# A change to a kernel

A Trainium2 kernel in raw Bass. Each change is traced through the code before it is run; then its result is given, and at the end why.

## The inputs

From the reference program:

~~~python
kernel_name = 'mk_gnn_preln_d1_gnn_r8_89997f'
_drawn_inputs = setup_inputs
def setup_inputs(seed: int=0):
    np.random.seed(seed)
    _w = jnp.asarray
    def _rec_inputs():
        import jax
        import jax.numpy as jnp
        _gk = jax.random.key(seed)
        x = -0.0009044 + 1 * jax.random.normal(jax.random.fold_in(_gk, 1), (12500, 32), jnp.float32)
        _s = jax.random.randint(jax.random.fold_in(_gk, 2), (200000,), 0, 12500, jnp.int32)
        _d = jax.random.randint(jax.random.fold_in(_gk, 3), (200000,), 0, 12500, jnp.int32)
        _loop = jnp.arange(12500, dtype=jnp.int32)
        src = jnp.concatenate([_s, _d, _loop])
        dst = jnp.concatenate([_d, _s, _loop])
        _o = jnp.argsort(dst, stable=True)
        src = src[_o]
        dst = dst[_o]
        edge_attr_32 = 0.000196303 + 1.00016 * jax.random.normal(jax.random.fold_in(_gk, 11), (412500, 32), jnp.float32)
        return (x, src, dst, edge_attr_32)
    x, src, dst, edge_attr_32 = _rec_inputs()
    def _L0_gnn_setup():
        import jax, jax.numpy as jnp
        import numpy as np
        N_NODES = 6250
        N_EDGES = 100000
        X_DIM = 32
        E_DIM = 32
        HID = 64
        OUT = 32
        key = jax.random.key(seed)
        ks = jax.random.split(key, 6)
        x = jax.random.normal(ks[0], (N_NODES, X_DIM), dtype=jnp.float32)
        edge_index = jax.random.randint(ks[1], (2, N_EDGES), 0, N_NODES, dtype=jnp.int64)
        edge_attr = jax.random.normal(ks[2], (N_EDGES, E_DIM), dtype=jnp.float32)
        in_dim = 2 * X_DIM + E_DIM
        W1 = jax.random.normal(ks[3], (in_dim, HID), dtype=jnp.float32) * (1.0 / np.sqrt(in_dim))
        b1 = jnp.zeros((HID,), dtype=jnp.float32)
        W2 = jax.random.normal(ks[4], (HID, OUT), dtype=jnp.float32) * (1.0 / np.sqrt(HID))
        b2 = jnp.zeros((OUT,), dtype=jnp.float32)
        return {'x': x, 'edge_index': edge_index, 'edge_attr': edge_attr, 'W1': W1, 'b1': b1, 'W2': W2, 'b2': b2}
    _L0_gnn_all = _L0_gnn_setup()
    _L0_gnn_in = {k: v for k, v in _L0_gnn_all.items() if k in ('W1', 'b1', 'W2', 'b2')}
    del _L0_gnn_all
    return {'x': x, 'src': src, 'dst': dst, 'edge_attr_32': edge_attr_32, 'L0_gnn_W1': _L0_gnn_in['W1'], 'L0_gnn_b1': _L0_gnn_in['b1'], 'L0_gnn_W2': _L0_gnn_in['W2'], 'L0_gnn_b2': _L0_gnn_in['b2']}
def setup_inputs(seed=0):
    import zlib
    import numpy as np
    out = dict(_drawn_inputs(seed))
    spreads = {'L0_gnn_b1': (0.0, 0.1), 'L0_gnn_b2': (0.0, 0.1)}
    factors = {}
    for name, (base, spread) in spreads.items():
        noise = np.random.default_rng([zlib.crc32(name.encode()), seed]).standard_normal(out[name].shape)
        drawn = base * np.exp(spread * noise) if base else spread * noise
        out[name] = jnp.asarray(drawn.astype(out[name].dtype))
    for name, factor in factors.items():
        out[name] = (out[name] * factor).astype(out[name].dtype)
    return out
~~~

## The kernel

This version passes the check below. Parts that the changes do not touch are left out, as marked.

~~~python
from contextlib import ExitStack
import concourse.bass as bass
from concourse import mybir
F32 = mybir.dt.float32
F32R = mybir.dt.float32r
F16 = mybir.dt.float16
BF16 = mybir.dt.bfloat16
I32 = mybir.dt.int32
U32 = mybir.dt.uint32
ALU = mybir.AluOpType
ACT = mybir.ActivationFunctionType
AX = mybir.AxisListType
P = 128
Q = 4
COLS = 8
CE = P * COLS
RING = 8
PRE = 3
LAG = 2
AHEAD = 4
MIX = P
GROUP = 8
KEYS = 4
WIN = 64
ANY = P * Q
OUT_PART = 28
EPS = 1e-5
def gnn_layer(nc, x, src, dst, edge_attr, W1, b1, W2, b2, out):
    N, D = x.shape
    E = src.shape[0]
    HID = W1.shape[1]
    C = -(-E // CE)
    LAST = E - CE
    T = -(-N // P)
    TAIL = N - (T - 1) * P
    TG = -(-T // Q)
    NB = -(-C // P)
    NP_ROWS = T * P + WIN
    BATCHES = (C - PRE) // 2
    CLASSES = -(-T // GROUP)
    ONE_TILE = T - GROUP * (CLASSES - 1) <= Q
    assert ONE_TILE
    assert D == 32 and HID == 64 and W2.shape[1] == D and (C - PRE) % RING == 0
    FULLP = N // T
    REST = N - FULLP * T
    assert FULLP < P
    h_dram = nc.dram_tensor("h_rows", (N, D), F32, kind="Internal").ap()
    term_dram = nc.dram_tensor("term_rows", (NP_ROWS, HID), F32, kind="Internal").ap()
    loc_dram = nc.dram_tensor("loc_rows", (C, CE), BF16, kind="Internal").ap()
    keep_dram = nc.dram_tensor("keep_rows", (C, CE), BF16, kind="Internal").ap()
    end_dram = nc.dram_tensor("end_rows", (C, CE), BF16, kind="Internal").ap()
    key_dram = nc.dram_tensor("key_rows", (PRE + 2 * BATCHES + 2, 2 * MIX), F16, kind="Internal").ap()
    def rows_of(b):
        return min(P, C - b * P)
    ctx = ExitStack()
    with ctx:
        def sb(name, shape, dt=F32):
            return ctx.enter_context(nc.sbuf_tensor(name, shape, dt))
        def pb(name, shape=(P, 4 * P)):
            return ctx.enter_context(nc.psum_tensor(name, list(shape), F32))
        def sem(name):
            return ctx.enter_context(nc.semaphore(name))
        best = sb("best", [P, NP_ROWS])
        h_win = sb("h_win", [P, Q * TG, D])
        hot = sb("hot", [P, CLASSES, 2 * MIX], F32R)
        table = [sb(f"table{n}", [P, Q * TG, D], F32R) for n in range(2)]
        masked = sb("masked", [P, 2, 2 * MIX])
        key_ring = sb("key_ring", [P, KEYS, 2, 2, MIX], F16)
        firsts = sb("firsts", [1, C], I32)
        feat = sb("feat", [P, RING, COLS, 2 * D])
# ... lines 71 to 82 left out
        zeros = sb("zeros", [WIN, HID])
# ... lines 84 to 90 left out
        w1_rep = sb("w1_rep", [P, HID])
# ... lines 92 to 101 left out
        any_dst_h = sb("any_dst_h", [P, Q, P])
# ... lines 103 to 111 left out
        at = T * HID
# ... lines 113 to 117 left out
            "p (a e) -> p a e", a=2) for n in range(2))
        keep_stage = keep_ring[:].rearrange("p (a q) e -> p a q e", a=2)
        key_part = [z.bitcast(I32).rearrange("p (b e) -> p b e", b=NB)
                    for z in (any_dst_h[:].rearrange("p b c -> p (b c)"), masked[:].rearrange("p t e -> p (t e)"))]
        key_stage = key_ring[:].rearrange("p k c a e -> p (k c a e)")[:, 0:NB * 2 * MIX].rearrange(
            "p (b a e) -> p b a e", b=NB, a=2)
        cent = best[:, 0:T * D].rearrange("p (t d) -> p t d", d=D)
# ... lines 125 to 133 left out
        ps_hid = pb("ps_hid")
# ... lines 135 to 149 left out
        PIECES = [(0, FULLP // 16 * 16), (FULLP // 16 * 16, FULLP)]
# ... lines 151 to 160 left out
        S = {n: sem(n) for n in s_names.split()}
# ... lines 162 to 174 left out
        NPART = FULLP + 1
        part = Q * -(-TG // 4)
        h_parts = [(a, min(a + part, T)) for a in range(0, T, part)]
        out_parts = [(a, min(a + OUT_PART, T)) for a in range(0, T, OUT_PART)]
        PER_HALF = [16 * (sum(z > a for a, z in PIECES) + (REST > t0)) for t0, _ in halves]
        EVEN = sum(PER_HALF)
        attr = edge_attr.rearrange("e f -> (e f)")
        NBD = 4 + 2 + 2 + 3 * Q
        AUX = 16 * 5
        def known(s):
            return isinstance(s, int)
        def later(i, n):
            return not known(i) or n > 0
        def steps(eng, step, after={}):
            for v in range(PRE):
                step(0, v)
                if v in after:
                    after[v]()
            with eng.Fori(0, (C - PRE) // RING) as i:
                for u in range(RING):
                    step(i, PRE + u)
        def got(slot, turn):
            per = 16 * (COLS - 1)
            return 16 * COLS + turn * per if slot < PRE else turn * per + per
        def any_steps(eng, any_step):
            with eng.Fori(0, E // ANY) as c:
                any_step(c, c * ANY)
            any_step(E // ANY, E - ANY)
# ... lines 203 to 213 left out
        def win_dmas(dma, dram, tile, to_dram, t0, t1, done):
            full = min(t1, T - 1)
            d = dram[t0 * P:full * P, :].rearrange("(t p) d -> p t d", p=P)
            s_ = tile[:, t0:full, :]
            (dma(d, s_) if to_dram else dma(s_, d)).then_inc(done, 16)
            if t1 == T:
                d = dram[(T - 1) * P:N, :]
                s_ = tile[0:TAIL, T - 1, :]
                (dma(d, s_) if to_dram else dma(s_, d)).then_inc(done, 16)
        def node_terms(eng, copy, par):
            groups = list(range(par, TG, 2))
            def take_turned(n):
                eng.wait_ge(s_ht_turned[par], n + 1)
                if n >= 2:
                    eng.wait_ge(s_term_made[par], n - 1)
                copy(turned_h[par][:, n % 2, :], ps_made[par][:, 0:P]).then_inc(s_ht_out[par], 1)
            take_turned(0)
            for n, g in enumerate(groups):
                if n + 1 < len(groups):
                    take_turned(n + 1)
                eng.wait_ge(s_term_made[par], n + 1)
                z = min(Q * g + Q, T)
                copy(term_stage[:, Q * g:z, :],
                     ps_made[par][:, 2 * P:4 * P].rearrange("p (t k) -> p t k", t=Q)[:, 0:z - Q * g, :]
                     ).then_inc(s_term_out[par], 1)
        block = ctx.enter_context(nc.Block())
        @block.sync
        def _(sp):
# ... lines 242 to 245 left out
            def load_idx(at, slot):
                sp.dma_start(idx_ring[:, slot, :].rearrange("p (b q) -> p b q", b=2),
                             src[at:at + CE].rearrange("(b p q) -> p b q", b=2, q=Q)
                             if known(at) else src[bass.ds(at, CE)].rearrange("(b p q) -> p b q", b=2, q=Q)
                             ).then_inc(s_idx[slot], 16)
            def load_key(row, slot):
                sp.dma_start(key_ring[:, slot, :, :, :].rearrange("p c a e -> p (c a e)"),
                             key_dram[bass.ds(row, 2), :].rearrange("(o c) e -> o (c e)", o=1)
                             .broadcast_to([P, 4 * MIX])).then_inc(s_key[slot], 16)
            def load_aux(s, slot):
                first = sp.value_load(firsts[0:1, bass.ds(s, 1)], min_val=0, max_val=N - 1)
                sp.dma_start(loc_ring[:, slot, :],
                             loc_dram[bass.ds(s, 1), :].rearrange("a (r e) -> (a r) e", r=2).unsqueeze(1)
                             .broadcast_to([2, WIN, ANY])).then_inc(s_aux[slot], 16)
                for b in range(2):
                    sp.dma_start(term_ring[HID * b:HID * b + HID, slot, HID * b:HID * b + HID],
                                 term_dram[bass.ds(first, WIN), :]).then_inc(s_aux[slot], 16)
                sp.dma_start(keep_ring[:, slot, :],
                             keep_dram[bass.ds(s, 1), :].rearrange("a (q c) -> (a q) c", q=Q).unsqueeze(1)
                             .broadcast_to([Q, D, 2 * P])).then_inc(s_aux[slot], 16)
                sp.dma_start(end_ring[:, slot, :], end_dram[bass.ds(s, 1), :].rearrange("a (p k) -> (a p) k", p=P)
                             ).then_inc(s_aux[slot], 16)
# ... lines 268 to 295 left out
            for b in range(NB):
# ... lines 297 to 301 left out
                sp.dma_start(end_dram[b * P:b * P + r, :], end_stage[0:r, b % 2, :]).then_inc(s_staged_out[b % 2], 16)
                sp.wait_ge(S["loc_staged"], b + 1)
                sp.dma_start(loc_dram[b * P:b * P + r, :], loc_stage[0:r, b % 2, :]).then_inc(s_staged_out[b % 2], 16)
            sp.wait_ge(S["key_staged"], 1)
            for b in range(NB):
                r = rows_of(b)
                sp.dma_start(key_dram[b * P:b * P + r, :], key_stage[0:r, b, :, :].rearrange("r a e -> r (a e)")
                             ).then_inc(S["key_stored"], 16)
            sp.wait_ge(S["zeros_ready"], 1)
            sp.dma_start(key_dram[C:C + 2, :].rearrange("c (p k) -> (c p) k", k=32), zeros[0:16, 0:16].bitcast(F16)
                         ).then_inc(S["key_stored"], 16)
            sp.dma_start(term_dram[T * P:NP_ROWS, :], zeros[:]).then_inc(S["term_stored"], 16)
            for a, z in h_parts:
                groups = -(-z // Q)
                sp.wait_ge(s_term_out[0], (groups + 1) // 2)
                sp.wait_ge(s_term_out[1], groups // 2)
                sp.dma_start(term_dram[a * P:z * P, :].rearrange("(t p) k -> p t k", p=P),
                             term_stage[:, a:z, :]).then_inc(S["term_stored"], 16)
            sp.wait_ge(S["key_stored"], 16 * (NB + 1))
            for m in range(KEYS):
                load_key(PRE + 2 * m, m)
            sp.wait_ge(S["firsts_in"], 32)
            sp.wait_ge(S["blocks_ready"], 3)
            for n in range(2):
                sp.wait_ge(s_staged_out[n], 48 * ((NB + 1 - n) // 2))
            sp.wait_ge(S["term_stored"], 16 * (1 + len(h_parts)))
            for s in range(RING - LAG):
                load_aux(s, s)
            def step(s, slot, at):
                sp.wait_ge(S["feat_turned"], s - (RING - 1))
                load_idx(at, slot)
                if not known(s) or s - LAG >= RING:
                    sp.wait_ge(S["pick_ready"], s - (LAG + RING - 1))
                load_aux(s - LAG, (slot - LAG) % RING)
            def next_key(i, n):
                sp.wait_ge(S["mask_done"], i * 8 + 2 * (n - KEYS + 2))
                load_key(i * 8 + (PRE + 2 * n), n % KEYS)
            ahead = RING + 4
            turns = (C - 1 - ahead) // RING
            for s in range(RING, ahead):
# ... lines 342 to 353 left out
                sp.wait_ge(S["pick_ready"], s - (RING - 1))
                load_aux(s, s % RING)
            next_key(0, BATCHES)
            sp.wait_ge(S["feat_turned"], C)
            win_dmas(sp.dma_start, x, x_win, False, 0, T, S["x_win_in"])
            sp.wait_ge(S["best_done"], C)
            sp.wait_ge(S["flag_ready"], 1)
            with sp.If(sp.value_load(flag[0:1, 0:1], min_val=0, max_val=1)):
                def any_step(c, at):
                    sp.wait_ge(S["any_done"], c + 1)
                    sp.dma_start(feat[:, 0, 0:Q, D:2 * D],
                                 attr[bass.ds(at * D, ANY * D)].rearrange("(p q k) -> p q k", p=P, q=Q)
                                 ).then_inc(S["any_in"], 16)
                    for n, vec in enumerate((src, dst)):
                        sp.dma_start(any_idx[:, n, :], vec[bass.ds(at, ANY)].rearrange("(p q) -> p q", q=Q)
                                     ).then_inc(S["any_in"], 16)
                    sp.dma_start(any_dst, dst[bass.ds(at, ANY)].rearrange("(a e) -> a e", a=1)
                                 ).then_inc(S["any_in"], 16)
# ... lines 372 to 377 left out
        def _(pool):
# ... lines 379 to 398 left out
            def step(i, v):
                slot = v % RING
                pool.wait_ge(s_idx[slot], (i + v // RING) * 16 + 16)
                pool.sem_inc(S["chunk_begun"], 1)
                for k in range(COLS):
                    if k != Q - 1 or (known(i) and v < PRE):
                        nc.gpsimd.indirect_dma_start(
                            feat[:, slot, k, 0:D], None, h_dram,
                            bass.IndirectOffsetOnAxis(ap=idx_ring[:, slot, k:k + 1].bitcast(U32), axis=0),
                        ).then_inc(s_gather[slot], 16)
            steps(pool, step)
            pool.wait_ge(S["flag_ready"], 1)
            with pool.If(pool.value_load(flag[0:1, 0:1], min_val=0, max_val=1)):
                def any_step(c, at):
                    pool.wait_ge(S["any_in"], c * 64 + 64)
                    pool.sem_inc(S["any_gather_begun"], 1)
                    for q in range(Q):
                        for n, to in enumerate((feat[:, 0, q, 0:D], any_dst_h[:, 0, D * q:D * q + D])):
                            nc.gpsimd.indirect_dma_start(
                                to, None, h_dram,
                                bass.IndirectOffsetOnAxis(ap=any_idx[:, n, q:q + 1].bitcast(U32), axis=0),
                            ).then_inc(s_any_gather[q], 16)
                any_steps(pool, any_step)
        @block.tensor
        def _(pe):
# ... lines 424 to 444 left out
            def turn_features(i, v):
                slot, turn = v % RING, i + v // RING
                pe.wait_ge(s_gather[slot], got(slot, turn))
                pe.wait_ge(S["attr_set"], i * RING + v + 1)
                if later(i, v):
                    pe.wait_ge(S["feat_t_ready"], i * RING + v)
                for c in range(4):
                    to = 2 * P * (c % 2) + P * (c // 2)
                    mm = pe.transpose(ps_feat[:, to:to + P],
                                      feat[:, slot, 2 * c:2 * c + 2, :].rearrange("p a k -> p (a k)"), ident[:])
                mm.then_inc(S["feat_turned"], 1)
            def first_layer(i, v):
                slot, two = v % RING, v % 2
                pe.wait_ge(S["feat_t_ready"], i * RING + v + 1)
                if later(i, v):
                    pe.wait_ge(S["hid_ready"], i * RING + v)
                pe.matmul(ps_hid[:], w1_blk[:], feat_t[:, two, :], start=True, stop=False, skip_group_check=True)
                if not known(i) or v >= PRE:
                    m, part = i * 4 + (v - PRE) // 2, (v - PRE) % 2
                    pe.wait_ge(S["mask_done"], m * 2 + 4)
                    for t in range(2):
                        pe.matmul(ps_hid[HID:P, 2 * P:3 * P], w1_rep[:], masked[:, t, MIX * part:MIX * part + MIX],
                                  start=False, stop=False, skip_group_check=True)
                pe.wait_ge(S["edge_hot_ready"], i * RING + v + 1)
                pe.wait_ge(s_aux[slot], (i + v // RING) * AUX + AUX)
                pe.matmul(ps_hid[:], term_ring[:, slot, :], edge_hot[:, two, :, :].rearrange("p b c -> p (b c)"),
                          start=False, stop=True, skip_group_check=True).then_inc(S["hid_sum"], 1)
            def second_layer(i, v):
                two = v % 2
                pe.wait_ge(S["hid_ready"], i * RING + v + 1)
                if later(i, v):
                    pe.wait_ge(S["val_ready"], i * RING + v)
                for r in range(2):
                    mm = pe.matmul(val_sums[HID * r:HID * r + HID, :], w2_blk[:],
                                   hidden[:, two, r, :, :].rearrange("p b n -> p (b n)"), start=True, stop=True,
                                   skip_group_check=True)
                mm.then_inc(S["val_sum"], 1)
            def turn_ends(i, v):
                two = v % 2
                pe.wait_ge(S["run_ready"], i * RING + v + 1)
                if later(i, v):
                    pe.wait_ge(S["ends_split"], i * RING + v)
                for b in range(2):
                    mm = pe.transpose(ps_ends[:, P * b:P * b + P], running[:, two, b, :], ident[:])
                mm.then_inc(S["ends_turned"], 1)
            def pick_ends(i, v):
                two = v % 2
                pe.wait_ge(S["ends_split"], i * RING + v + 1)
                pe.wait_ge(S["end_hot_ready"], i * RING + v + 1)
                if later(i, v):
                    pe.wait_ge(S["best_done"], i * RING + v)
                for b in range(2):
                    for half in range(2):
                        mm = pe.matmul(ps_pick, ends[half][:, two, b, :],
                                       end_hot[:, two, Q * b:Q * b + Q, :].rearrange("p q n -> p (q n)"),
                                       start=(b == 0 and half == 0), stop=(b == 1 and half == 1))
                mm.then_inc(S["pick_ready"], 1)
            def select(m, classes):
                for c in classes:
                    if c == 0:
                        pe.wait_ge(S["mask_done"], m * 2 + 2)
                    pe.wait_ge(S["hot_ready"], m * CLASSES + (c + 1))
                    for t in range(1 if c == CLASSES - 1 else 2):
                        last = CLASSES - 1 if t == 0 else CLASSES - 2
                        for half in range(2):
                            at = GROUP * c + Q * t
                            mm = pe.matmul(row_sums[t], table[half][:, at:at + Q, :].rearrange("p t d -> p (t d)"),
                                           hot[:, c, :], start=(c == 0 and t == 0 and half == 0),
                                           stop=(c == last and half == 1), skip_group_check=True)
                    mm.then_inc(S["hot_used"], 1)
            GAPS = (((0, 1), (2,), (3, 4), (5,), (6,)), ((7, 8), (9, 10), (11, 12), (), ()))
            def step(i, v):
                if not known(i) or v == PRE - 1:
                    gaps = GAPS[(v - PRE + 1) % 2]
                    m = i * 4 + (v - PRE + 1) // 2
                else:
                    gaps = ((),) * 5
                    m = 0
                if later(i, v):
                    first_layer(i, v - 1)
                select(m, gaps[0])
                if later(i, v - 1):
                    turn_ends(i, v - 2)
                select(m, gaps[1])
                turn_features(i, v)
                select(m, gaps[2])
                if later(i, v):
                    second_layer(i, v - 1)
                select(m, gaps[3])
                if later(i, v - 1):
                    pick_ends(i, v - 2)
                select(m, gaps[4])
            def turn_worst():
                pe.wait_ge(S["worst_ready"], 1)
                pe.transpose(ps_flag[0:1, :], worst[:], ident[:]).then_inc(S["flag_turned"], 1)
            for par in range(2):
                pe.wait_ge(s_term_out[par], (TG + 1 - par) // 2)
            def begin_mixed():
                turn_worst()
                pe.wait_ge(S["low_ready"], 1)
                pe.wait_ge(S["flag_ready"], 1)
            def clear_mixed():
                pe.wait_ge(S["cols_cleared"], RING)
            steps(pe, step, {1: begin_mixed, PRE - 1: clear_mixed})
            first_layer(0, C - 1)
            turn_ends(0, C - 2)
            second_layer(0, C - 1)
            pick_ends(0, C - 2)
            turn_ends(0, C - 1)
            pick_ends(0, C - 1)
            pe.wait_ge(S["flag_ready"], 1)
            with pe.If(pe.value_load(flag[0:1, 0:1], min_val=0, max_val=1)):
                def any_step(c, at):
                    for q in range(Q):
                        pe.wait_ge(s_any_gather[q], c * 32 + 32)
                    for k in range(2):
                        pe.transpose(ps_feat[:, P * k:P * k + P],
                                     feat[:, 0, 2 * k:2 * k + 2, :].rearrange("p a k -> p (a k)"), ident[:])
                    pe.transpose(ps_ends[:, 0:P], any_dst_h[:, 0, :], ident[:]).then_inc(S["any_turned"], 1)
                    pe.wait_ge(S["any_t_ready"], c * 2 + 2)
                    for k in range(2):
                        pe.matmul(ps_hid[:, P * k:P * k + P], w1_blk[:], feat_t[:, 0, P * k:P * k + P],
                                  start=True, stop=False, skip_group_check=True)
                        mm = pe.matmul(ps_hid[:, P * k:P * k + P],
                                       w1_dst[:, 2 * k:2 * k + 2, :].rearrange("p t k -> p (t k)"), running[:, 0, 0, :],
                                       start=False, stop=True, skip_group_check=True)
                    mm.then_inc(S["any_hid_sum"], 1)
                    pe.wait_ge(S["any_hid_ready"], c + 1)
                    for k in range(2):
                        mm = pe.matmul(val_sums[HID * k:HID * k + HID, 0:P], w2_blk[:],
                                       hidden[:, 0, 0, k, :], start=True, stop=True, skip_group_check=True)
                    mm.then_inc(S["any_val_sum"], 1)
# ... lines 577 to 587 left out
        def _(act):
            def load_attr(at, part):
                act.dma_start(attr_ring[:, part, :].rearrange("p (b n) -> p b n", b=2),
                              attr[bass.ds(at * D, CE * D)].rearrange("(b p n) -> p b n", b=2, p=P)
                              ).then_inc(s_attr[part], 16)
# ... lines 593 to 624 left out
            def rectify(i, v):
                act.wait_ge(S["hid_sum"], i * RING + v + 1)
                nc.scalar.activation(hidden[:, v % 2, :, :, :].rearrange("p r b n -> p (r b n)"), ps_hid[:], ACT.Relu,
                                     bias=b1_col[:, 0:1]).then_inc(S["hid_ready"], 1)
            def take_ends(i, v):
                act.wait_ge(S["ends_turned"], i * RING + v + 1)
                nc.scalar.copy(ends[0][:, v % 2, :, :], ps_ends.rearrange("p (b c) -> p b c", b=2)
                               ).then_inc(S["ends_ready"], 1)
            def take_features(i, v, at):
                act.wait_ge(S["feat_turned"], i * RING + v + 1)
                nc.scalar.copy(feat_t[:, v % 2, :], ps_feat[:]).then_inc(S["feat_t_ready"], 1)
                if not known(i) or v + RING < C:
                    set_attr(i, v + RING)
                if at is not None:
                    act.wait_ge(S["attr_set"], i * RING + v + RING + 1)
                    load_attr(at, v % AHEAD)
            def add_bias(i, v):
                act.wait_ge(S["val_sum"], i * RING + v + 1)
                if later(i, v):
                    act.wait_ge(S["run_ready"], i * RING + v)
                nc.scalar.activation(biased, val_sums, ACT.Identity, bias=b2_col[:, 0:1]).then_inc(S["val_ready"], 1)
            def step(i, v, at):
                if later(i, v):
                    rectify(i, v - 1)
                if later(i, v - 1):
                    take_ends(i, v - 2)
                take_features(i, v, at)
                if later(i, v):
                    add_bias(i, v - 1)
            act.wait_ge(S["w_in"], 16 * NBD)
            def at_of(s):
                n = s + RING + AHEAD
                return n * CE if n < C - 1 else LAST if n == C - 1 else None
# ... lines 658 to 665 left out
            for v in range(lead + RING * turns, C):
                step(0, v, at_of(v))
            rectify(0, C - 1)
            take_ends(0, C - 2)
            add_bias(0, C - 1)
            take_ends(0, C - 1)
            act.wait_ge(S["flag_ready"], 1)
            with act.If(act.value_load(flag[0:1, 0:1], min_val=0, max_val=1)):
                def any_step(c, at):
                    act.wait_ge(S["any_turned"], c + 1)
                    nc.scalar.copy(feat_t[:, 0, 0:2 * P], ps_feat[:, 0:2 * P]).then_inc(S["any_t_ready"], 1)
                    nc.scalar.copy(running[:, 0, 0, :], ps_ends[:, 0:P]).then_inc(S["any_t_ready"], 1)
                    act.wait_ge(S["any_hid_sum"], c + 1)
                    nc.scalar.activation(hidden[:, 0, 0, :, :].rearrange("p b n -> p (b n)"), ps_hid[:, 0:2 * P],
                                         ACT.Relu, bias=b1_col[:, 0:1]).then_inc(S["any_hid_ready"], 1)
                    act.wait_ge(S["any_val_sum"], c + 1)
                    nc.scalar.activation(running[:, 1, 0, :], val_sums[:, 0:P], ACT.Identity,
                                         bias=b2_col[:, 0:1]).then_inc(S["any_val_ready"], 1)
                any_steps(act, any_step)
        @block.vector
        def _(dve):
# ... lines 687 to 722 left out
                                               in1=rstd[0:NPART, a:z].unsqueeze(2).broadcast_to([NPART, z - a, D]),
                                               op0=ALU.max, op1=ALU.mult).then_inc(S["h_even_done"], 1)
            nc.vector.memset(h_win[:, T - 1:Q * TG, :], 0.0).then_inc(S["pads"], 1)
            for slot in range(PRE, RING):
                nc.vector.memset(feat[:, slot, Q - 1, 0:D], 0.0).then_inc(S["cols_cleared"], 1)
            dve.wait_ge(S["dst_in"], 16 * (NB + 1))
            nc.vector.tensor_copy(base[:, 0, :], dst_rows[:, :, 0]).then_inc(S["base_step"], 1)
            dve.wait_ge(S["base_step"], 1)
# ... lines 731 to 787 left out
                                    ALU.bitwise_and).then_inc(S["key_step"], 1)
            dve.wait_ge(S["key_step"], 4)
            nc.vector.tensor_copy(key_stage[:, :, 1, :], high).then_inc(S["key_staged"], 1)
            for t in range(2):
                nc.vector.memset(masked[:, t, :], 0.0).then_inc(S["mask_done"], 1)
            dve.wait_ge(S["const_ready"], 5)
            nc.vector.tensor_copy(class_at[:], class_i[:])
            for k in range(Q):
# ... lines 796 to 799 left out
            for k in range(COLS):
                nc.vector.tensor_copy(iota_view[:, k, :], iota_i[:])
            nc.vector.engine_nop().then_inc(S["const_ready"], 1)
            node_terms(dve, nc.vector.tensor_copy, 1)
            dve.wait_ge(S["high_ready"], 1)
            nc.vector.tensor_tensor(table[1][:], h_win[:], table[0][:].bitcast(F32), ALU.subtract).then_inc(S["low_ready"], 1)
            def build_hot(i, n, classes):
                dve.wait_ge(s_key[n % KEYS], i * 16 + (n // KEYS * 16 + 16))
                for c in classes:
                    if later(i, n):
                        dve.wait_ge(S["hot_used"], i * (4 * CLASSES) + ((n - 1) * CLASSES + c + 1))
                    nc.vector.tensor_scalar(hot[:, c, :].rearrange("p (c e) -> p c e", c=2),
                                            key_ring[:, n % KEYS, :, 0, :], class_at[:, c:c + 1], None,
                                            ALU.is_equal).then_inc(S["hot_ready"], 1)
            def mask_rows(i, n):
                dve.wait_ge(S["hot_used"], i * (4 * CLASSES) + (n * CLASSES + CLASSES))
                for t in range(2):
                    nc.vector.scalar_tensor_tensor(
                        out=masked[:, t, :].rearrange("p (c e) -> p c e", c=2), in0=key_ring[:, n % KEYS, :, 1, :],
                        scalar=group_at[:, t:t + 1], in1=row_sums[t].rearrange("p (c e) -> p c e", c=2),
                        op0=ALU.is_equal, op1=ALU.mult).then_inc(S["mask_done"], 1)
            def scan(i, v):
                dve.wait_ge(S["val_ready"], i * RING + v + 1)
                nc.vector.tensor_tensor_scan(running[:, v % 2, :, :].rearrange("p b c -> p (b c)"),
                                             keep_ring[:, v % RING, :], biased, 0.0, ALU.mult,
                                             ALU.max).then_inc(S["run_ready"], 1)
            def place_edges(i, v):
                dve.wait_ge(s_aux[v % RING], (i + v // RING) * AUX + AUX)
                if later(i, v - 1):
                    dve.wait_ge(S["hid_sum"], i * RING + v - 1)
                nc.vector.tensor_scalar(edge_hot[:, v % 2, :, :].rearrange("p b c -> p (b c)"),
                                        loc_ring[:, v % RING, :], place[:, 0:1], None,
                                        ALU.is_equal).then_inc(S["edge_hot_ready"], 1)
            def place_ends(i, v):
                if later(i, v - 1):
                    dve.wait_ge(S["pick_ready"], i * RING + v - 1)
                nc.vector.tensor_tensor(end_hot[:, v % 2, :, :], iota_view,
                                        end_ring[:, v % RING, :].unsqueeze(2).broadcast_to([P, COLS, WIN]),
                                        ALU.is_equal).then_inc(S["end_hot_ready"], 1)
            def split_ends(i, v):
                dve.wait_ge(S["ends_ready"], i * RING + v + 1)
                nc.vector.tensor_tensor(ends[1][:, v % 2, :, :], ps_ends.rearrange("p (b c) -> p b c", b=2),
                                        ends[0][:, v % 2, :, :].bitcast(F32), ALU.subtract
                                        ).then_inc(S["ends_split"], 1)
            def keep_best(i, v):
                at = dve.value_load(firsts[0:1, bass.ds(i * RING + v, 1)], min_val=0, max_val=N - 1)
                dve.wait_ge(S["pick_ready"], i * RING + v + 1)
                if later(i, v):
                    dve.wait_ge(S["best_done"], i * RING + v)
                else:
                    dve.wait_ge(S["best_zero"], 1)
                for q in range(Q):
                    col = best[D * q:D * q + D, bass.ds(at, WIN)]
                    mm = nc.vector.tensor_tensor(col, ps_pick[D * q:D * q + D, WIN * q:WIN * q + WIN], col, ALU.max)
                mm.then_inc(S["best_done"], 1)
            EARLY, LATE = range(0, 7), range(7, CLASSES)
            def step(i, v):
                if later(i, v - 1):
                    scan(i, v - 2)
                place_edges(i, v)
                if not known(i):
                    if (v - PRE) % 2 == 0:
                        build_hot(i, (v - PRE) // 2 + 1, EARLY)
                        split_ends(i, v - 2)
                        mask_rows(i, (v - PRE) // 2)
                    else:
                        build_hot(i, (v - PRE) // 2 + 1, LATE)
                        split_ends(i, v - 2)
                elif v:
                    build_hot(i, 0, (EARLY, LATE)[v - 1])
                    if v > 1:
                        split_ends(i, v - 2)
                if later(i, v):
                    place_ends(i, v - 1)
                if later(i, v - 1):
                    keep_best(i, v - 2)
                if known(i):
                    dve.wait_ge(S["feat_turned"], v + 1)
                    nc.vector.memset(feat[:, v, Q - 1, 0:D], 0.0).then_inc(S["cols_cleared"], 1)
                if known(i) and v == 1:
                    dve.wait_ge(S["term_stored"], 16 * (1 + len(h_parts)))
                    nc.vector.memset(best[:], 0.0).then_inc(S["best_zero"], 1)
            def check():
                dve.wait_ge(S["flag_turned"], 1)
                nc.vector.tensor_reduce(flag_f[:], ps_flag[0:1, :], AX.X, ALU.max).then_inc(S["check_step"], 1)
                dve.wait_ge(S["check_step"], 7)
                nc.vector.tensor_scalar(flag[:], flag_f[:], 0.0, None, ALU.is_gt).then_inc(S["flag_ready"], 1)
            dve.wait_ge(S["const_ready"], 6)
            dve.wait_ge(S["firsts_in"], 32)
            steps(dve, step, {1: check})
            scan(0, C - 2)
            place_ends(0, C - 1)
            split_ends(0, C - 2)
            keep_best(0, C - 2)
            scan(0, C - 1)
            split_ends(0, C - 1)
            keep_best(0, C - 1)
            dve.wait_ge(S["best_done"], C)
            dve.wait_ge(S["flag_ready"], 1)
            with dve.If(dve.value_load(flag[0:1, 0:1], min_val=0, max_val=1)):
                nc.vector.memset(best[:], 0.0).then_inc(S["any_zero"], 1)
                dve.wait_ge(S["any_zero"], 1)
                dve.sem_inc(S["any_done"], 1)
                def any_step(c, at_):
                    dve.wait_ge(S["any_in"], c * 64 + 64)
                    dve.wait_ge(S["any_val_ready"], c + 1)
                    dve.sem_inc(S["any_begun"], 1)
                    with dve.Fori(0, P) as p:
                        for q in range(Q):
                            at = dve.value_load(any_dst[0:1, bass.ds(p * Q + q, 1)], min_val=0, max_val=N - 1)
                            col = best[D * q:D * q + D, bass.ds(at, 1)]
                            nc.vector.tensor_tensor(col, col, running[D * q:D * q + D, 1, 0, bass.ds(p, 1)], ALU.max)
                        dve.drain()
                    dve.sem_inc(S["any_done"], 1)
# ... lines 914 to 935 left out
_OUT = "out_dram"
def kernel(x, src, dst, edge_attr_32, L0_gnn_W1, L0_gnn_b1, L0_gnn_W2, L0_gnn_b2):
# ... lines 938 to 944 left out
    for name, a in given.items():
        a = np.ascontiguousarray(a)
        arrays[name + "_in"] = a
        aps[name] = nc.dram_tensor(name + "_in", a.shape, mybir.dt.from_np(a.dtype), kind="ExternalInput").ap()
    aps["out"] = nc.dram_tensor(_OUT, arrays["x_in"].shape, F32, kind="ExternalOutput").ap()
# ... lines 950 to 953 left out
~~~

## The check

Each version is built for the chip and then run in the instruction-level simulator with its race detector on. The run must end, and the outputs must be finite and agree with the reference within bounds. A version can fail by a data race, a semaphore race, a deadlock, NaN or inf, wrong values, a read of memory that it has not written, or a refusal by the build. The simulator fills memory that was never written with NaN and refuses most reads of bytes that still belong to an earlier tile.

## Change 1, to the kernel above

~~~diff
--- before.py
+++ after.py
@@ -15,8 +15,9 @@
 COLS = 8
 CE = P * COLS
 RING = 8
-PRE = 3
-LAG = 2
+FULL = 3
+PRE = 11
+LAG = 4
 AHEAD = 4
 MIX = P
 GROUP = 8
@@ -36,11 +37,11 @@
     TG = -(-T // Q)
     NB = -(-C // P)
     NP_ROWS = T * P + WIN
-    BATCHES = (C - PRE) // 2
+    BATCHES = (C - FULL) // 2
     CLASSES = -(-T // GROUP)
     ONE_TILE = T - GROUP * (CLASSES - 1) <= Q
     assert ONE_TILE
-    assert D == 32 and HID == 64 and W2.shape[1] == D and (C - PRE) % RING == 0
+    assert D == 32 and HID == 64 and W2.shape[1] == D and (C - PRE) % RING == 0 and (C - FULL) % 2 == 0
     FULLP = N // T
     REST = N - FULLP * T
     assert FULLP < P
@@ -49,7 +50,7 @@
     loc_dram = nc.dram_tensor("loc_rows", (C, CE), BF16, kind="Internal").ap()
     keep_dram = nc.dram_tensor("keep_rows", (C, CE), BF16, kind="Internal").ap()
     end_dram = nc.dram_tensor("end_rows", (C, CE), BF16, kind="Internal").ap()
-    key_dram = nc.dram_tensor("key_rows", (PRE + 2 * BATCHES + 2, 2 * MIX), F16, kind="Internal").ap()
+    key_dram = nc.dram_tensor("key_rows", (FULL + 2 * BATCHES + 2, 2 * MIX), F16, kind="Internal").ap()
     def rows_of(b):
         return min(P, C - b * P)
     ctx = ExitStack()
@@ -64,7 +65,7 @@
         h_win = sb("h_win", [P, Q * TG, D])
         hot = sb("hot", [P, CLASSES, 2 * MIX], F32R)
         table = [sb(f"table{n}", [P, Q * TG, D], F32R) for n in range(2)]
-        masked = sb("masked", [P, 2, 2 * MIX])
+        masked = sb("masked", [P, 2, 2, 2 * MIX])
         key_ring = sb("key_ring", [P, KEYS, 2, 2, MIX], F16)
         firsts = sb("firsts", [1, C], I32)
         feat = sb("feat", [P, RING, COLS, 2 * D])
@@ -118,7 +119,7 @@
             "p (a e) -> p a e", a=2) for n in range(2))
         keep_stage = keep_ring[:].rearrange("p (a q) e -> p a q e", a=2)
         key_part = [z.bitcast(I32).rearrange("p (b e) -> p b e", b=NB)
-                    for z in (any_dst_h[:].rearrange("p b c -> p (b c)"), masked[:].rearrange("p t e -> p (t e)"))]
+                    for z in (any_dst_h[:].rearrange("p b c -> p (b c)"), masked[:, 0, :, :].rearrange("p t e -> p (t e)"))]
         key_stage = key_ring[:].rearrange("p k c a e -> p (k c a e)")[:, 0:NB * 2 * MIX].rearrange(
             "p (b a e) -> p b a e", b=NB, a=2)
         cent = best[:, 0:T * D].rearrange("p (t d) -> p t d", d=D)
@@ -195,7 +196,7 @@
                     step(i, PRE + u)
         def got(slot, turn):
             per = 16 * (COLS - 1)
-            return 16 * COLS + turn * per if slot < PRE else turn * per + per
+            return 16 * COLS + turn * per if slot < FULL else turn * per + per
         def any_steps(eng, any_step):
             with eng.Fori(0, E // ANY) as c:
                 any_step(c, c * ANY)
@@ -319,7 +320,7 @@
                              term_stage[:, a:z, :]).then_inc(S["term_stored"], 16)
             sp.wait_ge(S["key_stored"], 16 * (NB + 1))
             for m in range(KEYS):
-                load_key(PRE + 2 * m, m)
+                load_key(FULL + 2 * m, m)
             sp.wait_ge(S["firsts_in"], 32)
             sp.wait_ge(S["blocks_ready"], 3)
             for n in range(2):
@@ -335,7 +336,7 @@
                 load_aux(s - LAG, (slot - LAG) % RING)
             def next_key(i, n):
                 sp.wait_ge(S["mask_done"], i * 8 + 2 * (n - KEYS + 2))
-                load_key(i * 8 + (PRE + 2 * n), n % KEYS)
+                load_key(i * 8 + (FULL + 2 * n), n % KEYS)
             ahead = RING + 4
             turns = (C - 1 - ahead) // RING
             for s in range(RING, ahead):
@@ -401,7 +402,7 @@
                 pool.wait_ge(s_idx[slot], (i + v // RING) * 16 + 16)
                 pool.sem_inc(S["chunk_begun"], 1)
                 for k in range(COLS):
-                    if k != Q - 1 or (known(i) and v < PRE):
+                    if k != Q - 1 or (known(i) and v < FULL):
                         nc.gpsimd.indirect_dma_start(
                             feat[:, slot, k, 0:D], None, h_dram,
                             bass.IndirectOffsetOnAxis(ap=idx_ring[:, slot, k:k + 1].bitcast(U32), axis=0),
@@ -459,11 +460,11 @@
                 if later(i, v):
                     pe.wait_ge(S["hid_ready"], i * RING + v)
                 pe.matmul(ps_hid[:], w1_blk[:], feat_t[:, two, :], start=True, stop=False, skip_group_check=True)
-                if not known(i) or v >= PRE:
-                    m, part = i * 4 + (v - PRE) // 2, (v - PRE) % 2
-                    pe.wait_ge(S["mask_done"], m * 2 + 4)
+                if v >= FULL:
+                    m, part = i * 4 + (v - FULL) // 2, (v - FULL) % 2
+                    pe.wait_ge(S["mask_done"], m * 2 + 2)
                     for t in range(2):
-                        pe.matmul(ps_hid[HID:P, 2 * P:3 * P], w1_rep[:], masked[:, t, MIX * part:MIX * part + MIX],
+                        pe.matmul(ps_hid[HID:P, 2 * P:3 * P], w1_rep[:], masked[:, (v - FULL) // 2 % 2, t, MIX * part:MIX * part + MIX],
                                   start=False, stop=False, skip_group_check=True)
                 pe.wait_ge(S["edge_hot_ready"], i * RING + v + 1)
                 pe.wait_ge(s_aux[slot], (i + v // RING) * AUX + AUX)
@@ -501,8 +502,8 @@
                 mm.then_inc(S["pick_ready"], 1)
             def select(m, classes):
                 for c in classes:
-                    if c == 0:
-                        pe.wait_ge(S["mask_done"], m * 2 + 2)
+                    if c == 0 and not (known(m) and m == 0):
+                        pe.wait_ge(S["mask_done"], m * 2)
                     pe.wait_ge(S["hot_ready"], m * CLASSES + (c + 1))
                     for t in range(1 if c == CLASSES - 1 else 2):
                         last = CLASSES - 1 if t == 0 else CLASSES - 2
@@ -512,27 +513,23 @@
                                            hot[:, c, :], start=(c == 0 and t == 0 and half == 0),
                                            stop=(c == last and half == 1), skip_group_check=True)
                     mm.then_inc(S["hot_used"], 1)
-            GAPS = (((0, 1), (2,), (3, 4), (5,), (6,)), ((7, 8), (9, 10), (11, 12), (), ()))
+            GAPS = (((6, 7), (8, 9), (10, 11), (12,), ()), ((), (), (0, 1), (2, 3), (4, 5)))
             def step(i, v):
-                if not known(i) or v == PRE - 1:
-                    gaps = GAPS[(v - PRE + 1) % 2]
-                    m = i * 4 + (v - PRE + 1) // 2
-                else:
-                    gaps = ((),) * 5
-                    m = 0
-                if later(i, v):
+                m = i * 4 + (v - 1) // 2
+                gaps = GAPS[v % 2] if v else ((),) * 5
+                turn_features(i, v)
+                select(m, gaps[0])
+                if v >= 1:
                     first_layer(i, v - 1)
-                select(m, gaps[0])
-                if later(i, v - 1):
-                    turn_ends(i, v - 2)
                 select(m, gaps[1])
-                turn_features(i, v)
+                if v >= 2:
+                    second_layer(i, v - 2)
                 select(m, gaps[2])
-                if later(i, v):
-                    second_layer(i, v - 1)
+                if v >= 3:
+                    turn_ends(i, v - 3)
                 select(m, gaps[3])
-                if later(i, v - 1):
-                    pick_ends(i, v - 2)
+                if v >= 4:
+                    pick_ends(i, v - 4)
                 select(m, gaps[4])
             def turn_worst():
                 pe.wait_ge(S["worst_ready"], 1)
@@ -545,12 +542,16 @@
                 pe.wait_ge(S["flag_ready"], 1)
             def clear_mixed():
                 pe.wait_ge(S["cols_cleared"], RING)
-            steps(pe, step, {1: begin_mixed, PRE - 1: clear_mixed})
+            steps(pe, step, {0: begin_mixed, RING - 1: clear_mixed})
             first_layer(0, C - 1)
+            second_layer(0, C - 2)
+            turn_ends(0, C - 3)
+            pick_ends(0, C - 4)
+            second_layer(0, C - 1)
             turn_ends(0, C - 2)
-            second_layer(0, C - 1)
+            pick_ends(0, C - 3)
+            turn_ends(0, C - 1)
             pick_ends(0, C - 2)
-            turn_ends(0, C - 1)
             pick_ends(0, C - 1)
             pe.wait_ge(S["flag_ready"], 1)
             with pe.If(pe.value_load(flag[0:1, 0:1], min_val=0, max_val=1)):
@@ -644,13 +645,13 @@
                     act.wait_ge(S["run_ready"], i * RING + v)
                 nc.scalar.activation(biased, val_sums, ACT.Identity, bias=b2_col[:, 0:1]).then_inc(S["val_ready"], 1)
             def step(i, v, at):
+                take_features(i, v, at)
                 if later(i, v):
                     rectify(i, v - 1)
                 if later(i, v - 1):
-                    take_ends(i, v - 2)
-                take_features(i, v, at)
-                if later(i, v):
-                    add_bias(i, v - 1)
+                    add_bias(i, v - 2)
+                if later(i, v - 2):
+                    take_ends(i, v - 3)
             act.wait_ge(S["w_in"], 16 * NBD)
             def at_of(s):
                 n = s + RING + AHEAD
@@ -666,8 +667,10 @@
             for v in range(lead + RING * turns, C):
                 step(0, v, at_of(v))
             rectify(0, C - 1)
+            add_bias(0, C - 2)
+            take_ends(0, C - 3)
+            add_bias(0, C - 1)
             take_ends(0, C - 2)
-            add_bias(0, C - 1)
             take_ends(0, C - 1)
             act.wait_ge(S["flag_ready"], 1)
             with act.If(act.value_load(flag[0:1, 0:1], min_val=0, max_val=1)):
@@ -723,7 +726,7 @@
                                                in1=rstd[0:NPART, a:z].unsqueeze(2).broadcast_to([NPART, z - a, D]),
                                                op0=ALU.max, op1=ALU.mult).then_inc(S["h_even_done"], 1)
             nc.vector.memset(h_win[:, T - 1:Q * TG, :], 0.0).then_inc(S["pads"], 1)
-            for slot in range(PRE, RING):
+            for slot in range(FULL, RING):
                 nc.vector.memset(feat[:, slot, Q - 1, 0:D], 0.0).then_inc(S["cols_cleared"], 1)
             dve.wait_ge(S["dst_in"], 16 * (NB + 1))
             nc.vector.tensor_copy(base[:, 0, :], dst_rows[:, :, 0]).then_inc(S["base_step"], 1)
@@ -788,8 +791,6 @@
                                     ALU.bitwise_and).then_inc(S["key_step"], 1)
             dve.wait_ge(S["key_step"], 4)
             nc.vector.tensor_copy(key_stage[:, :, 1, :], high).then_inc(S["key_staged"], 1)
-            for t in range(2):
-                nc.vector.memset(masked[:, t, :], 0.0).then_inc(S["mask_done"], 1)
             dve.wait_ge(S["const_ready"], 5)
             nc.vector.tensor_copy(class_at[:], class_i[:])
             for k in range(Q):
@@ -800,6 +801,8 @@
             for k in range(COLS):
                 nc.vector.tensor_copy(iota_view[:, k, :], iota_i[:])
             nc.vector.engine_nop().then_inc(S["const_ready"], 1)
+            dve.wait_ge(S["loc_staged"], NB)
+            nc.vector.memset(best[:, T * HID:NP_ROWS], 0.0).then_inc(S["best_zero"], 1)
             node_terms(dve, nc.vector.tensor_copy, 1)
             dve.wait_ge(S["high_ready"], 1)
             nc.vector.tensor_tensor(table[1][:], h_win[:], table[0][:].bitcast(F32), ALU.subtract).then_inc(S["low_ready"], 1)
@@ -815,7 +818,7 @@
                 dve.wait_ge(S["hot_used"], i * (4 * CLASSES) + (n * CLASSES + CLASSES))
                 for t in range(2):
                     nc.vector.scalar_tensor_tensor(
-                        out=masked[:, t, :].rearrange("p (c e) -> p c e", c=2), in0=key_ring[:, n % KEYS, :, 1, :],
+                        out=masked[:, n % 2, t, :].rearrange("p (c e) -> p c e", c=2), in0=key_ring[:, n % KEYS, :, 1, :],
                         scalar=group_at[:, t:t + 1], in1=row_sums[t].rearrange("p (c e) -> p c e", c=2),
                         op0=ALU.is_equal, op1=ALU.mult).then_inc(S["mask_done"], 1)
             def scan(i, v):
@@ -847,38 +850,30 @@
                 if later(i, v):
                     dve.wait_ge(S["best_done"], i * RING + v)
                 else:
-                    dve.wait_ge(S["best_zero"], 1)
+                    dve.wait_ge(S["best_zero"], 2)
                 for q in range(Q):
                     col = best[D * q:D * q + D, bass.ds(at, WIN)]
                     mm = nc.vector.tensor_tensor(col, ps_pick[D * q:D * q + D, WIN * q:WIN * q + WIN], col, ALU.max)
                 mm.then_inc(S["best_done"], 1)
-            EARLY, LATE = range(0, 7), range(7, CLASSES)
+            EARLY, LATE = range(0, 6), range(6, CLASSES)
             def step(i, v):
-                if later(i, v - 1):
+                place_edges(i, v)
+                if v % 2 == 0:
+                    build_hot(i, v // 2, EARLY)
+                else:
+                    build_hot(i, v // 2, LATE)
+                if v >= 2:
                     scan(i, v - 2)
-                place_edges(i, v)
-                if not known(i):
-                    if (v - PRE) % 2 == 0:
-                        build_hot(i, (v - PRE) // 2 + 1, EARLY)
-                        split_ends(i, v - 2)
-                        mask_rows(i, (v - PRE) // 2)
-                    else:
-                        build_hot(i, (v - PRE) // 2 + 1, LATE)
-                        split_ends(i, v - 2)
-                elif v:
-                    build_hot(i, 0, (EARLY, LATE)[v - 1])
-                    if v > 1:
-                        split_ends(i, v - 2)
-                if later(i, v):
-                    place_ends(i, v - 1)
-                if later(i, v - 1):
-                    keep_best(i, v - 2)
-                if known(i):
+                if v >= 2 and v % 2 == 0:
+                    mask_rows(i, v // 2 - 1)
+                if v >= 3:
+                    split_ends(i, v - 3)
+                    place_ends(i, v - 3)
+                if v >= 4:
+                    keep_best(i, v - 4)
+                if known(i) and v < FULL:
                     dve.wait_ge(S["feat_turned"], v + 1)
                     nc.vector.memset(feat[:, v, Q - 1, 0:D], 0.0).then_inc(S["cols_cleared"], 1)
-                if known(i) and v == 1:
-                    dve.wait_ge(S["term_stored"], 16 * (1 + len(h_parts)))
-                    nc.vector.memset(best[:], 0.0).then_inc(S["best_zero"], 1)
             def check():
                 dve.wait_ge(S["flag_turned"], 1)
                 nc.vector.tensor_reduce(flag_f[:], ps_flag[0:1, :], AX.X, ALU.max).then_inc(S["check_step"], 1)
@@ -886,13 +881,20 @@
                 nc.vector.tensor_scalar(flag[:], flag_f[:], 0.0, None, ALU.is_gt).then_inc(S["flag_ready"], 1)
             dve.wait_ge(S["const_ready"], 6)
             dve.wait_ge(S["firsts_in"], 32)
-            steps(dve, step, {1: check})
+            dve.wait_ge(S["term_stored"], 16 * (1 + len(h_parts)))
+            nc.vector.memset(best[:, 0:T * HID], 0.0).then_inc(S["best_zero"], 1)
+            steps(dve, step, {0: check})
             scan(0, C - 2)
+            split_ends(0, C - 3)
+            place_ends(0, C - 3)
+            keep_best(0, C - 4)
+            scan(0, C - 1)
+            split_ends(0, C - 2)
+            place_ends(0, C - 2)
+            keep_best(0, C - 3)
+            split_ends(0, C - 1)
             place_ends(0, C - 1)
-            split_ends(0, C - 2)
             keep_best(0, C - 2)
-            scan(0, C - 1)
-            split_ends(0, C - 1)
             keep_best(0, C - 1)
             dve.wait_ge(S["best_done"], C)
             dve.wait_ge(S["flag_ready"], 1)
~~~

### Trace

1. Hunks in order.
- Constants: FULL=3 takes the old role of PRE; PRE=11, LAG=4. C=ceil(412500/1024)=403, (403-11)%8=0, 49 loop trips. BATCHES=200, key_dram 405 rows, both unchanged. T=98, CLASSES=13, NP_ROWS=12608.
- `masked` gains a two-slot axis (2 KiB more per partition); `key_part` aliases slot 0.
- `got`, `load_key`, `next_key`, pool gather, column memsets: PRE renamed FULL.
- `first_layer` and `select`: mask_done targets lowered by 2; slot `(v-FULL)//2 % 2`.
- PE, ACT and DVE steps reordered with deeper lags; new GAPS, hooks at v=0 and v=7, new tails.
- The `masked` memsets go, with their 2 mask_done increments.
- The `best` memset is split in two; best_zero target 2.
- `next_key`'s wait `i * 8 + 2 * (n - KEYS + 2)` is untouched. With LAG=4, SP preloads aux for s=0..3.

2. Batch counts. DVE builds batch v//2: EARLY 0..5 at even v, LATE 6..12 at odd v. PE selects batch (v-1)//2: classes 0..5 at odd v, 6..12 at even v. Step 1 selects 0..5 of batch 0, step 2 selects 6..12, so hot_used reaches 13. The 403 DVE steps build batches 0..200 plus EARLY of batch 201 at s=402. That wait is s_key[1] >= 48*16+(5//4*16+16)=800 for i=48, v=18, n=9: recomputed, 9//4*16+16=48, so 768+48=816, which is 51 loads of slot 1 (keys 1,5,...,201).

3. Does key 201 ever load? Originally DVE built batches 0..200 (i=48, v=10: n=4, batch 200 being 196+4=196? recomputed: (10-3)//2+1=4 with the original 50 trips, i=49, gives 200). The final SP load is `next_key(0, BATCHES)`, n=200, row 3+400=403, reading rows 403..404, the last two of the 405-row key_dram. Key 201 would need row 405, out of bounds, so no such load can exist. Slot 1 receives keys 1,5,...,197: 50 loads, s_key[1]=800.

4. The last trip again, with care. In the loop v=PRE+u=11..18, global s=i*8+v, i=0..48; last s=384+18=402. At v=18, `build_hot(i, 9, EARLY)`, batch 48*4+9=201, slot 9%4=1. The wait is `i * 16 + (n // KEYS * 16 + 16)` = 768+32+16=816 > 800. Is the wait right on earlier trips? At i=0, n=9: 48, keys 1,5,9, three loads; consistent. So the formula is exact and demands the 51st load. Nothing guards the call: `if v % 2 == 0: build_hot(i, v // 2, EARLY)` runs on every trip. DVE stalls for ever at s=402, and PE (`pick_ends` needs end_hot_ready, best_done) and SP (`best_done` >= C) stall behind it. The SP loop that calls `next_key` is left out, but the diff does not touch it, and the printed final call with key_dram's size bounds the keys at 200. This deadlock is certain if the run gets that far.

5. Is key_ring overwritten earlier than allowed? `next_key(i, n)` overwrites the slot of batch n-4 after mask_done >= 2(n-2). Formerly mask_done = 2 + 2*(batches masked), so 2n-4 meant batches up to n-4 masked, exactly. Now the offset of 2 is gone: 2n-4 means batches 0..n-3 are masked. The wait is stricter, so the overwrite is safe, but later.

6. Can the stricter wait deadlock early? Key n needs mask_rows(n-3), at DVE step 2(n-3)+2=2n-4; it is needed at DVE step 2n. SP is in order, though, and interleaves `load_idx(s)` after feat_turned >= s-7 and `load_aux(s-4)` after pick_ready >= s-11. Where next_key(n) sits among SP steps is left out (`ahead = 12`). If it follows SP step s', DVE step 2n-4 needs aux up to chunk 2n-4, loaded at SP step 2n. The final call shows next_key(200) after all aux loads, mask_done >= 396, batch 197 masked at DVE step 396: reachable. For the loop, the placement decides: with `turns`=(402-12)//8=48 and four keys per turn, keys 4..199 are 196 calls, 192 in the loop plus four outside. If the loop ends near s=396 with key about 197 to 199, key n sits near SP step 2n-2 to 2n+2, which is marginal against the required 2n; formerly mask(n-4) sat at DVE step 2n-5 with aux at SP step 2n-3. A placement before step 2n would hang earlier, which is the same class of failure.

7. Start-up order. The removed memsets: PE reads `masked` slot (v-3)//2%2 only after mask_done >= 2m+2; mask_rows(0) at DVE step 2 writes both t of slot 0, giving 2, read in first_layer(3). Written before read. The loop slot: v-1=10..17 gives (10-3)//2=3, slot 1, batch 3+4i, parity matching `n % 2` on DVE. The write over slot 0 by mask_rows(2) at DVE step 6 waits hot_used >= 39, from select in PE step 6, which follows first_layer(3), (4) and (5) in PE matmul order; the Trainium skill (PSUM page) states matmuls complete in program order. Closed. The alias `key_part` is last read by key staging, many semaphore hops before hot_used.

8. row_sums: select class 0 of batch m waits mask_done >= 2m, so both reads of batch m-1 finished; for m=0 no earlier batch precedes. `begin_mixed` runs after PE step 0 and waits low_ready before the first select at step 1, and flag_ready from `check` after DVE step 0, which needs only aux 0, key 0 and feat_turned 1. No cycle.

9. Cleared columns. `cols_cleared >= 8` now sits after step 7, before turn_features(8) reuses slot 0. turn_features(3..7) read columns memset early on DVE; PE has waited low_ready, incremented later on the same DVE queue by an instruction behind semaphore waits. That ordering is by a later instruction on one engine, many instructions on, and first_layer waits on edge_hot_ready as well; a small residual risk of a race report.

10. Aux ring. load_aux(c) waits pick_ready >= c-7, pick of c-8 done, which follows scan, place_ends and first_layer of that chunk. pick(c-8) is in PE step c-4, needing aux c-5 and DVE step c-5: loaded earlier. Safe and live.

11. Double buffers. `hidden[v%2]`: rectify(v) waits hid_sum v+1; first_layer(v) in step v+1 follows second_layer(v-2) in step v. `running`: scan(v) waits val_ready v+1, from add_bias(v) after val_sum v+1 in PE step v+2, after turn_ends(v-2) in step v+1. `ends[0]`: take_ends(v) after turn_ends(v) in step v+3, after pick(v-2) in step v+2. The tails keep these orders.

12. `best`: the upper memset follows `loc_staged >= NB`; keep/end stage aliases are left out and not judged. The lower one follows term_stored; keep_best(0) waits best_zero >= 2, both memsets.

13. Weighing. The race suspicions of steps 7 to 12 close or rest on unprinted aliases. The wait for s_key[1] >= 816 against 800 available is certain on every schedule, and the tightened next_key wait could only bring a hang sooner. The forecast is a deadlock.

Verdict before the run: it deadlocks (chance of passing: 4 in 100).

### Result

The version deadlocked.

~~~text
DeadlockException: Deadlock detected!
simulate(): machine quiescent with 7 timeline(s) still parked — deadlock:
  The program has branches, so an instruction said to be still to come may never run.
  Core 0: DVE is stuck at I-5050 (RegisterAlu, just before kernel.py:814): key_in1 (Sem201) is 800 and must be >= 816. Everything found on this core that adds to it has run; SP I-698 (DMACopy, kernel.py:253) is the last in program order.
  Core 0: SP is stuck at I-869 (EventSemaphore, just before kernel.py:362): best_done (Sem149) is 398 and must be >= 403. DVE I-4545 (TensorTensor, kernel.py:856) adds 1 on each pass of its loop, and DVE is stuck in that loop at I-5050; 11 more instructions would add to it.
  Core 0: PE is stuck at I-2940 (EventSemaphore, just before kernel.py:489): run_ready (Sem144) is 400 and must be >= 401. DVE I-4500 (TensorScalarPtr, kernel.py:826) adds 1 on each pass of its loop, and DVE is stuck in that loop at I-5050; 9 more instructions would add to it.
  Core 0: PL is stuck at I-5651 (EventSemaphore, just after kernel.py:418): barrier_Pool_Activation_PE_DVE_SP_gather (Sem96) is 0 and must be >= 4. ACT I-5642 (Drain, just after kernel.py:685) would add 1, but comes 24 instructions after I-3705, where ACT is stuck; 3 more instructions would add to it.
  Core 0: ACT is stuck at I-3705 (Activation, kernel.py:646): run_ready (Sem144) is 400 and must be >= 401. DVE I-4500 (TensorScalarPtr, kernel.py:826) adds 1 on each pass of its loop, and DVE is stuck in that loop at I-5050; 9 more instructions would add to it.
~~~

## Trying a fix

Steps 3 and 4 found it: DVE's `key_in1` is 800 and must reach 816, the 51st load of slot 1, for batch 201. Supplying that zero key, rows 405 and 406, keeps DVE's build-ahead order; shifting `build_hot` would shorten its lead.

~~~diff
--- before.py
+++ after.py
@@ -51,5 +51,5 @@
     keep_dram = nc.dram_tensor("keep_rows", (C, CE), BF16, kind="Internal").ap()
     end_dram = nc.dram_tensor("end_rows", (C, CE), BF16, kind="Internal").ap()
-    key_dram = nc.dram_tensor("key_rows", (FULL + 2 * BATCHES + 2, 2 * MIX), F16, kind="Internal").ap()
+    key_dram = nc.dram_tensor("key_rows", (FULL + 2 * BATCHES + 4, 2 * MIX), F16, kind="Internal").ap()
     def rows_of(b):
         return min(P, C - b * P)
@@ -310,5 +310,5 @@
                              ).then_inc(S["key_stored"], 16)
             sp.wait_ge(S["zeros_ready"], 1)
-            sp.dma_start(key_dram[C:C + 2, :].rearrange("c (p k) -> (c p) k", k=32), zeros[0:16, 0:16].bitcast(F16)
+            sp.dma_start(key_dram[C:C + 4, :].rearrange("c (p k) -> (c p) k", k=32), zeros[0:32, 0:16].bitcast(F16)
                          ).then_inc(S["key_stored"], 16)
             sp.dma_start(term_dram[T * P:NP_ROWS, :], zeros[:]).then_inc(S["term_stored"], 16)
@@ -356,4 +356,5 @@
                 load_aux(s, s % RING)
             next_key(0, BATCHES)
+            next_key(0, BATCHES + 1)
             sp.wait_ge(S["feat_turned"], C)
             win_dmas(sp.dma_start, x, x_win, False, 0, T, S["x_win_in"])
~~~

Slot 1 then counts 51 loads, 816. The new call waits for `mask_done` >= 398, reached at DVE step 398, before step 402 needs the key; slot 1's old key 197 is masked by then. Rows 403 to 406 are written as zeros before any load. PE never selects batch 201, so values stay. The unrun tails and the `cols_cleared` ordering of step 9 remain as risks, along with aliases in left-out lines. A pass is likely. Chance of passing: 80 in 100.

The patched version passed the check.

The run confirms the 51st load of slot 1, in the simulator only and not on a chip. It tests the three hunks together and proves none alone. The patch cures the fault and keeps DVE's build-ahead. It leaves a little useless work in place: DVE still builds six classes of batch 201 that no `select` reads. `next_key`'s wait is a separate matter, and loosening it alone would not cure this fault: it could be `i * 8 + 2 * (n - KEYS + 1)`, since the lowered counts make it stricter than the overwrite needs.

## Why change 1 failed

The rule comes from the code: each batch that `build_hot` builds needs its own `load_key` into slot `n % KEYS`. In the earlier kernel the index `(v - PRE) // 2 + 1` ended at batch 200 on the last trip, the batch whose key the last `next_key` loads. A chip would hang too: the Trainium skill (Debugging Trainium Hangs) names unsatisfiable semaphore waits as a cause.

The trace in hindsight. Step 4 decided it. One detail there is false: "PE (`pick_ends` needs end_hot_ready, best_done)". PE stops earlier, in `turn_ends(0, C - 3)`, on run_ready. Step 2's first "=800" (right: 816) and step 3's "i=48" (right: i=49) were corrected in place.

Step 6 guessed the key placement in the left-out SP loop, and step 12 left aliases unjudged. The first run reached chunk 402, so the tightened `next_key` wait of step 6 hung nothing earlier, and the patched version keeps it. Step 9's column ordering also stands there with no simulator report.

To carry over. When a change shifts a pipeline stage's index against the loop counter, evaluate that stage's wait on the last trip. Compare it with the producer's total increments for that ring slot and with the rows of the tensor the producer reads.
